# A change to a kernel

A Trainium2 kernel in raw Bass. Each change is traced through the code before it is run; then its result is given, and at the end why.

## The inputs

From the reference program:

~~~python
kernel_name = 'mk_flamingo_gated_d1_seqx_r4_f274e8'
~~~

The reference program's inputs, by name, type and shape:

~~~text
x: float32 [4, 512, 256]
ctx_1024: float32 [4, 512, 256]
g_xattn: float32 [1]
g_ffn: float32 [1]
L0_xattn_igate_kernel: float32 [768, 4]
L0_xattn_igate_bias: float32 [4]
L0_xattn_fgate_kernel: float32 [768, 4]
L0_xattn_fgate_bias: float32 [4]
L0_xattn_outnorm_scale: float32 [256]
L0_ffn_gate_w: float32 [9, 256]
L0_ffn_dyn_gate_w: float32 [8, 128, 256]
L0_ffn_dyn_up_w: float32 [8, 128, 256]
L0_ffn_dyn_down_w: float32 [8, 256, 128]
L0_ffn_sh_gate_w: float32 [1, 512, 256]
L0_ffn_sh_up_w: float32 [1, 512, 256]
L0_ffn_sh_down_w: float32 [1, 256, 512]
~~~

## The kernel

This version passes the check below. Parts that the changes do not touch are left out, as marked.

~~~python
import concourse.bass as bass
from concourse import mybir
from contextlib import ExitStack
def gated_mlstm_moe_block(nc, A, out):
    fp32, f32r, bf16, i32 = (mybir.dt.float32, mybir.dt.float32r, mybir.dt.bfloat16, mybir.dt.int32)
    ALU = mybir.AluOpType
    ACT = mybir.ActivationFunctionType
    AX = mybir.AxisListType
    P = 128
    B, SEQ, HD = 4, 512, 256
    NH, DH = 4, 64
    DA = DH + 1
    NC = SEQ // P
    NT = B * NC
    T = B * SEQ
    KH = HD // P
    E, EI = 8, 128
    SI = 512
    IC = SI // P
    CAP = 320
    EJ = 3
    EROWS = [128, 128, 64]
# ... lines 23 to 28 stand in the diff
    with ctx:
        def sb(name, shape, dt=fp32):
            return ctx.enter_context(nc.sbuf_tensor(name, shape, dt))
        def sem(name):
            return ctx.enter_context(nc.semaphore(name))
        def bank(name):
            return ctx.enter_context(nc.psum_tensor(name, [P, 512], fp32))
        def order(h):
            return (h % 2) * 2 + h // 2
        def bc(ap, axis, n):
            ap = ap.unsqueeze(axis)
            shape = list(ap.shape)
            shape[axis] = n
            return ap.to_broadcast(shape)
        xs = sb("xs", [P, NT, HD])
        v_aug = sb("v_aug", [P, NT, NH, DA])
        kT = sb("kT", [P, KH, T])
        qT = sb("qT", [P, KH, T])
        x2T = sb("x2T", [P, KH, T])
        normed = sb("normed", [P, 2, NC, HD])
        wgu_sh = sb("wgu_sh", [P, 2, KH, SI])
        wd_sh = sb("wd_sh", [P, IC, HD])
        wgu_dyn = sb("wgu_dyn", [P, 2, E, KH, EI])
# ... lines 52 to 58 stand in the diff
        out_scale = sb("out_scale", [P, HD])
        ident = sb("ident", [P, P])
# ... lines 61 to 64 left out
        iota1 = sb("iota1", [P, P], bf16)
# ... lines 66 to 76 left out
        m_half = sb("m_half", [P, 16])
# ... lines 78 to 86 stand in the diff
        dr = sb("dr", [P, NC, NH, P], f32r)
        u_t = sb("u_t", [P, NC, B, NH])
        w_t = sb("w_t", [P, NC, B, NH])
        n_t = sb("n_t", [P, NC, B, NH])
# ... lines 91 to 100 stand in the diff
        st_s = sb("st_s", [P, 16])
# ... lines 102 to 104 left out
        mean = sb("mean", [P, 16])
        var_eps = sb("var_eps", [P, 16])
        rstd = sb("rstd", [P, 16])
        den = sb("den", [P, 16])
# ... lines 109 to 114 stand in the diff
        lsh = sb("lsh", [P, NC, E])
# ... lines 116 to 123 left out
        before = sb("before", [P, NC, E])
# ... lines 125 to 135 left out
        t9 = sb("t9", [P, NC, E + 1])
        e9 = sb("e9", [P, NC, E + 1])
# ... lines 138 to 140 left out
        pk = sb("pk", [P, NC * E])
        onehot = sb("onehot", [P, NC * E, P], bf16)
        val = sb("val", [P, NT * E, NV], bf16)
# ... lines 144 to 146 left out
        slot_w = sb("slot_w", [P, E * EJ])
# ... lines 148 to 154 stand in the diff
        xg = k_flat[:, 0:n_xg].rearrange("p (r j h) -> p r j h", r=XR, j=EJ)
        xgT = k_flat[:, n_xg:n_xg + 2 * KH * CAP].rearrange("p (r k s) -> p r k s", r=2, k=KH)
        ys = q_flat[:, 0:n_ys].rearrange("p (r j h) -> p r j h", r=YR, j=EJ)
        act_d = q_flat[:, n_ys:n_ys + 2 * CAP].rearrange("p (r s) -> p r s", r=2)
# ... lines 159 to 177 stand in the diff
        small_in = sem("small_in")
        w_sh_in = sem("w_sh_in")
        w_dyn_in = sem("w_dyn_in")
        pool_step, dve_step, act_step = sem("pool_step"), sem("dve_step"), sem("act_step")
# ... lines 182 to 185 left out
        gate_w_ready = sem("gate_w_ready")
# ... lines 187 to 194 stand in the diff
        cols_psum, cols_ready = sem("cols_psum"), sem("cols_ready")
        d_psum, dexp_ready = sem("d_psum"), sem("dexp_ready")
        scores_psum = sem("scores_psum")
        c_ready, far_ready, near_psum = sem("c_ready"), sem("far_ready"), sem("near_psum")
# ... lines 199 to 212 stand in the diff
        slots_ready = sem("slots_ready")
# ... lines 214 to 220 left out
        @block.sync
# ... lines 222 to 235 stand in the diff
                    sp.dma_start(out_v[b - 1], xs[:, (b - 1) * NC:b * NC, :]).then_inc(o_stored[b - 1], 16)
            sp.wait_ge(o_ready, NC * B)
            sp.dma_start(out_v[B - 1], xs[:, (B - 1) * NC:B * NC, :]).then_inc(o_stored[B - 1], 16)
            for b in range(B):
                sp.wait_ge(x2_stored[b], 16)
                sp.wait_ge(o_stored[b], 16)
            sp.wait_ge(added, 16 * E * EJ)
        @block.gpsimd
        def _(pool):
            done = [0]
            def step(ins):
                done[0] += 1
                ins.then_inc(pool_step, 1)
                pool.wait_ge(pool_step, done[0])
# ... lines 250 to 265 left out
            pool.affine_select(out=tri_b[:, :], in_=tri_b[:, :], compare_op=ALU.is_ge, fill=0.0, base=0,
                               pattern=[[1, P]], channel_multiplier=-1)
            pool.affine_select(out=causal_b[:, :, :], in_=causal_b[:, :, :], compare_op=ALU.is_ge, fill=NEG, base=0,
                               pattern=[[0, NH], [1, P]], channel_multiplier=-1)
            pool.affine_select(out=tri_e[:, :, :], in_=tri_e[:, :, :], compare_op=ALU.is_gt, fill=0.0, base=0,
# ... lines 271 to 280 stand in the diff
                pool.tensor_tensor(rstd[:, 0:m], var_eps[:, 0:m], m_half[:, 0:m], ALU.pow).then_inc(signal, 1)
# ... lines 282 to 287 left out
            def add_x(b):
                pool.wait_ge(z_ready, b + 1)
                if b == 0:
                    pool.wait_ge(tanh_ready, 1)
                z = heads[:, b % 2, :, :, 0:DH]
# ... lines 293 to 310 stand in the diff
            def gather(e):
                if e >= XR:
                    pool.wait_ge(xgT_psum, e - XR + 1)
                for j in range(EJ):
                    pool.indirect_dma_start(
                        out=xg[0:EROWS[j], e % XR, j, :], out_offset=None, in_=x2_dram[:, :],
                        in_offset=bass.IndirectOffsetOnAxis(ap=slot_g[0:EROWS[j], e * EJ + j:e * EJ + j + 1], axis=0),
                        bounds_check=T - 1, oob_is_err=False).then_inc(gathered[e % XR], 16)
# ... lines 319 to 340 left out
        def _(act):
            done = [0]
            def step(ins):
                done[0] += 1
# ... lines 345 to 360 stand in the diff
            act.activation(n_row[:, :], mld[:, :], ACT.Exp, scale=-1.0)
# ... lines 362 to 368 left out
            act.wait_ge(small_in, 16 * 5)
            act.activation(tanh_g[:, :], g_pair[:, :], ACT.Tanh).then_inc(tanh_ready, 1)
            def decay(n):
                act.wait_ge(d_psum, n + 1)
# ... lines 373 to 378 stand in the diff
                    act.copy(x2T[:, k, b * SEQ:(b + 1) * SEQ], t_ps[:, :]).then_inc(x2T_ready, 1)
            def copy_route(b):
                act.wait_ge(route_psum, b + 1)
                if b >= 2:
# ... lines 383 to 411 stand in the diff
                    act.wait_ge(du_psum, e - 1)
                act.copy(xgT[:, e % 2, 0, :], s0_ps[:, 0:CAP])
                act.copy(xgT[:, e % 2, 1, :], d_ps[:, 0:CAP]).then_inc(xgT_ready, 1)
# ... lines 415 to 423 left out
            for e in range(E + 1):
                if e < E:
# ... lines 426 to 429 left out
                    act.activation(sig[:, e % 2, 0:CAP], g_ps[:, 0:CAP], ACT.Tanh, scale=0.5).then_inc(dsig_ready, 1)
                if e >= 1:
                    weigh(e - 1)
# ... lines 433 to 439 stand in the diff
                        pe.wait_ge(qT_act if k == 0 else qT_dve, b)
                    for c in range(NC):
# ... lines 442 to 464 stand in the diff
                    pe.transpose(dst[:, c * P:(c + 1) * P], row[:, c * P:(c + 1) * P], ident[:, :])
            pe.wait_ge(decsel_ready, 1)
            pe.matmul(y_ps[:, 0:B * 2 * NC], par_sel[:, :], dec_sel[:, :, :, :].rearrange("p b a c -> p (b a c)"),
# ... lines 468 to 474 stand in the diff
                tok = slice(n * P, (n + 1) * P)
# ... lines 476 to 484 left out
                for h in range(NH):
                    g = slice(DH * (h % 2), DH * (h % 2) + DH)
                    i = h // 2
                    last = pe.matmul(qk_ps[h % 2][:, i * P:(i + 1) * P], kT[g, i, tok], qT[g, i, tok],
# ... lines 489 to 498 stand in the diff
                    pe.wait_ge(c_ready, n + 1)
                    pe.wait_ge(state_ready, n + 1)
# ... lines 501 to 505 left out
                if n + 1 < NT:
                    pe.wait_ge(uv_ready, n + 2)
                    for h in range(NH):
                        g = slice(DH * (h % 2), DH * (h % 2) + DH)
                        last = pe.matmul(kv_ps[g, h // 2, :], v_aug[:, n + 1, h, 0:DH], uv[:, (n + 1) % 2, h, :],
# ... lines 511 to 517 stand in the diff
                    if k >= 1:
                        pe.wait_ge(x2T_ready, KH * b + k)
                    for c in range(NC):
                        last = pe.transpose(t_ps[:, c * P:(c + 1) * P], normed[:, b % 2, c, k * P:(k + 1) * P],
                                            ident[:, :])
                    last.then_inc(x2T_psum, 1)
# ... lines 524 to 531 left out
            def count(b):
# ... lines 533 to 539 left out
# ... lines 540 to 545 stand in the diff
                        m = c * E + e
                        last = pe.matmul(slots_ps[:, e * EJ * NV:(e + 1) * EJ * NV], onehot[:, m, :],
                                         val_j[:, m, :, :].rearrange("p j v -> p (j v)"),
# ... lines 549 to 567 stand in the diff
                    last = pe.matmul(y_ps[:, 0:HD], act_sh[:, b % 2, i, c * P:(c + 1) * P], wd_sh[:, i, :],
                                     start=(i == 0), stop=(i == IC - 1))
                last.then_inc(y_psum, 1)
            for it in range(B + 3):
                for j in range(NC):
# ... lines 573 to 592 stand in the diff
# ... lines 593 to 627 left out
        def _(dve):
            done = [0]
            def step(ins):
                done[0] += 1
                ins.then_inc(dve_step, 1)
                dve.wait_ge(dve_step, done[0])
            def variance(m, width, eps, ready):
# ... lines 635 to 639 left out
# ... lines 640 to 645 stand in the diff
                    last = dve.bn_stats(st[:, c, :], xs[:, b * NC + c, :])
# ... lines 647 to 650 left out
                if b >= 2:
                    dve.wait_ge(qT_psum, KH * (b - 1))
                for c in range(NC):
# ... lines 654 to 663 stand in the diff
# ... lines 664 to 672 left out
# ... lines 673 to 698 stand in the diff
            dve.tensor_tensor(mld[:, :], cs[:, :], m_row[:, :], ALU.add)
            dve.tensor_scalar(negm[:, :], m_row[:, :], -1.0, None, ALU.mult).then_inc(mrow_ready, 1)
# ... lines 701 to 730 left out
            def decay_scores(n):
# ... lines 732 to 736 left out
                for a in range(2):
                    m = slice(a * 2 * P, (a + 1) * 2 * P)
                    last = dve.scalar_tensor_tensor(out=cmat[:, n % 2, m], in0=qk_ps[a], scalar=QSCALE,
# ... lines 740 to 748 stand in the diff
            def new_state(n):
                b, c = divmod(n, NC)
                dve.wait_ge(near_psum, n + 1)
# ... lines 752 to 764 stand in the diff
# ... lines 765 to 773 left out
            def head_stats(b):
# ... lines 775 to 788 left out
# ... lines 789 to 801 stand in the diff
                    last = dve.bn_stats(st[:, c, :], xs[:, b * NC + c, :])
                step(last)
                variance(NC, HD, 1e-5, None)
# ... lines 805 to 816 stand in the diff
# ... lines 817 to 819 left out
                dve.tensor_tensor(lsh[:, :, :], lg, bc(lmax[:, :], 2, E), ALU.subtract).then_inc(lsh_ready, 1)
# ... lines 821 to 862 left out
            def capacity(b):
                dve.wait_ge(csum_psum, b + 1)
                dve.tensor_copy(pos[:, :, :], csum_ps).then_inc(csum_read, 1)
                dve.wait_ge(csum_read, b + 1)
                step(dve.tensor_scalar(l9[:, :, 0:E], pos[:, :, :], float(CAP), None, ALU.is_le))
                step(dve.tensor_tensor(keep9[:, :, 0:E], l9[:, :, 0:E], valid[:, :, :], ALU.mult))
                step(dve.tensor_scalar(l9[:, :, :], keep9[:, :, :], -NEG, NEG, ALU.mult, ALU.add))
# ... lines 870 to 875 stand in the diff
                step(dve.scalar_tensor_tensor(out=tile_j[:, :], in0=pf, scalar=float(2 * P), in1=tile_j[:, :],
# ... lines 877 to 884 stand in the diff
                dve.tensor_reduce(rsum[:, :], e9[:, :, :], AX.X, ALU.add)
                step(dve.tensor_reduce(sdyn[:, :], e9[:, :, 0:E], AX.X, ALU.add))
                step(dve.reciprocal(rsum[:, :], rsum[:, :]))
                step(dve.tensor_scalar(rsum[:, :], rsum[:, :], half_gf[:, :], None, ALU.mult))
                dve.tensor_tensor(w_shared[:, b * NC:(b + 1) * NC], e9[:, :, E], rsum[:, :], ALU.mult)
                step(dve.tensor_tensor(sdyn[:, :], sdyn[:, :], rsum[:, :], ALU.mult))
                step(dve.tensor_tensor(rw[:, :, :], rw[:, :, :], bc(sdyn[:, :], 2, E), ALU.mult))
                step(dve.tensor_tensor(rw[:, :, :], rw[:, :, :], kf, ALU.mult))
                rf = rw[:, :, :].rearrange("p c e -> p (c e)")
                vb = val[:, b * NC * E:(b + 1) * NC * E, :]
                if b >= 1:
                    dve.wait_ge(slots_psum, b)
                step(dve.tensor_copy(vb[:, :, 2], rf))
                step(dve.tensor_tensor(res[:, :], rf, vb[:, :, 2], ALU.subtract))
                step(dve.tensor_copy(vb[:, :, 3], res[:, :]))
                step(dve.tensor_tensor(res[:, :], res[:, :], vb[:, :, 3], ALU.subtract))
# ... lines 901 to 924 stand in the diff
                dve.scalar_tensor_tensor(out=xs[:, n, :], in0=y_ps[:, 0:HD], scalar=w_shared[:, n:n + 1],
                                         in1=xs[:, n, :], op0=ALU.mult, op1=ALU.add).then_inc(o_ready, 1)
# ... lines 927 to 955 stand in the diff
# ... lines 956 to 972 left out
def kernel(**inputs):
# ... lines 974 to 976 left out
    a = {k: np.asarray(v) for k, v in inputs.items()}
# ... lines 978 to 1006 stand in the diff
~~~

## The check

Each version is built for the chip and then run in the instruction-level simulator with its race detector on. The run must end, and the outputs must be finite and agree with the reference within bounds. A version can fail by a data race, a semaphore race, a deadlock, NaN or inf, wrong values, a read of memory that it has not written, or a refusal by the build. The simulator fills memory that was never written with NaN and refuses most reads of bytes that still belong to an earlier tile.

## Change 1, to the kernel above

~~~diff
--- before.py
+++ after.py
@@ -23,6 +23,8 @@
     NV = 5
     XR, YR = 3, 2
     EMPTY = 4096.0
+    HS = SEQ // 2
+    NG = IC * 2
     QSCALE = float(DH) ** -0.5
     NEG = -1.0e30
     ctx = ExitStack()
@@ -52,7 +54,8 @@
         wd_dyn = sb("wd_dyn", [P, E, HD])
         w_route = sb("w_route", [P, KH, E + 1])
         w_gates = sb("w_gates", [P, 3 * KH, 2 * NH])
-        b_gates = sb("b_gates", [P, 2 * NH])
+        b_rows = sb("b_rows", [P, 2])
+        w_rows = sb("w_rows", [P, 2 * KH, 2, 8, NH])
         g_pair = sb("g_pair", [P, 2])
         tanh_g = sb("tanh_g", [P, 2])
         half_gf = sb("half_gf", [P, 1])
@@ -78,9 +81,9 @@
         act_sh = sb("act_sh", [P, 2, IC, SEQ])
         fmin, fabs, fexp, u_row, w_row, n_row, av, av_lo = (act_sh[:, i // IC, i % IC, :] for i in range(2 * IC))
         ones_row, av_hi = fexp, fabs.bitcast(f32r)
-        a_row = sb("a_row", [P, SEQ])
+        sig = sb("sig", [P, 2, SEQ])
+        a_row, negm = sig[:, 0, :], sig[:, 1, :]
         m_row = sb("m_row", [P, SEQ])
-        negm = sb("negm", [P, SEQ])
         dec_row = sb("dec_row", [P, NC])
         dec_sel = sb("dec_sel", [P, B, 2, NC])
         dl = sb("dl", [P, SEQ], f32r)
@@ -91,10 +94,10 @@
         dec_t = sb("dec_t", [P, B, 2, NC])
         dexp = sb("dexp", [P, 2, NH * P])
         cmat = sb("cmat", [P, 2, NH * P])
-        gate_tok = dexp[:, :, :].rearrange("p q (c r) -> p q c r", c=NC)
+        gi_row, gf_row = dexp[:, 0, :], dexp[:, 1, :]
         cs, mld = cmat[:, 0, :], cmat[:, 1, :]
         uv = sb("uv", [P, 2, NH, DA])
-        state = sb("state", [P, 2, 2, DA])
+        state = sb("state", [P, 2, 2, 2 * DA])
         far = sb("far", [P, 2, NH, DA])
         heads = sb("heads", [P, 2, NC, NH, DA])
         st = sb("st", [P, 16, 6])
@@ -109,6 +112,9 @@
         rden = sb("rden", [P, 16])
         rden2 = sb("rden2", [P, 16])
         hscale = sb("hscale", [P, 16])
+        hshift = sb("hshift", [P, 16])
+        scale2 = sb("scale2", [P, NC])
+        shift2 = sb("shift2", [P, NC])
         logit = sb("logit", [P, 2, NC, E + 1])
         lmax = sb("lmax", [P, NC])
         labs = sb("labs", [P, NC, E])
@@ -148,7 +154,6 @@
         slot_id = sb("slot_id", [P, E * EJ])
         slot_s = sb("slot_s", [P, E * EJ], i32)
         slot_g = sb("slot_g", [P, E * EJ], i32)
-        sig = sb("sig", [P, 2, SEQ])
         k_flat = kT[:, :, :].rearrange("p k t -> p (k t)")
         q_flat = qT[:, :, :].rearrange("p k t -> p (k t)")
         n_xg, n_ys = XR * EJ * HD, YR * EJ * HD
@@ -159,19 +164,21 @@
         s0_ps, s1_ps, d_ps, h_ps, t_ps, g_ps, u_ps, y_ps = (
             bank(s) for s in ("s0_ps", "s1_ps", "d_ps", "h_ps", "t_ps", "g_ps", "u_ps", "y_ps"))
         qk_ps = [s_[:, 0:2 * P] for s_ in (s0_ps, s1_ps)]
-        far_ps = [s_[:, 2 * P:2 * P + 2 * DA].rearrange("p (i d) -> p i d", i=2) for s_ in (s0_ps, s1_ps)]
+        far_ps = [s_[:, 2 * P:2 * P + 2 * DA] for s_ in (s0_ps, s1_ps)]
         kv_ps = h_ps[:, NH * DA:NH * DA + 2 * DA].rearrange("p (a d) -> p a d", a=2)
+        gate_ps = [g_ps, u_ps, y_ps, h_ps]
+        gu_ps = [g_ps, u_ps]
         near_ps = h_ps[:, 0:NH * DA].rearrange("p (h d) -> p h d", h=NH)
         route_ps = t_ps[:, 0:NC * (E + 1)].rearrange("p (c e) -> p c e", c=NC)
         csum_ps = t_ps[:, 64:64 + NC * E].rearrange("p (c e) -> p c e", c=NC)
         slots_ps = t_ps[:, 128:128 + E * EJ * NV]
         x2_dram = nc.dram_tensor("x2_rows", (T, HD), fp32, kind="Internal").ap()
-        x_v = A["x"].rearrange("(b c p) h -> b p c h", c=NC, p=P)
-        v_v = A["ctx"].rearrange("(n p) (h d) -> n p h d", p=P, h=NH)
+        x_v = A["x"].rearrange("p (b c) h -> b p c h", c=NC)
+        v_v = A["ctx"].rearrange("p (b c) (h d) -> b p (c h) d", c=NC, h=NH)
         kT_v = A["ctxT"].rearrange("(k p) (b s) -> b p k s", p=P, s=SEQ)
-        x2_v = x2_dram.rearrange("(b c p) h -> b p c h", c=NC, p=P)
-        out_v = out.rearrange("b (c p) h -> b p c h", p=P)
-        out_rows = out.rearrange("b s h -> (b s) h")
+        x2_v = x2_dram.rearrange("(p b c) h -> b p c h", c=NC, b=B)
+        out_v = out.rearrange("p (b c) h -> b p c h", c=NC)
+        out_rows = out.rearrange("p n h -> (p n) h")
         x_in = [sem(f"x_in{b}") for b in range(B)]
         k_in = sem("k_in")
         v_in = sem("v_in")
@@ -187,8 +194,8 @@
         var1_ready, rstd1_ready = sem("var1_ready"), sem("rstd1_ready")
         q_ready = sem("q_ready")
         qT_psum, qT_act, qT_dve = sem("qT_psum"), sem("qT_act"), sem("qT_dve")
-        gates_psum, gates_tok, gates_rows = sem("gates_psum"), sem("gates_tok"), sem("gates_rows")
-        fabs_ready, softplus_ready = sem("fabs_ready"), sem("softplus_ready")
+        gates_psum, gf_ready, gi_ready = sem("gates_psum"), sem("gf_ready"), sem("gi_ready")
+        softplus_ready = sem("softplus_ready")
         mrow_ready, exps_ready = sem("mrow_ready"), sem("exps_ready")
         drows_ready = sem("drows_ready")
         decsel_ready = sem("decsel_ready")
@@ -199,14 +206,16 @@
         uv_ready, state_ready, heads_ready = sem("uv_ready"), sem("state_ready"), sem("heads_ready")
         hvar_ready, hrstd_ready, z_ready, x1_ready = (
             sem("hvar_ready"), sem("hrstd_ready"), sem("z_ready"), sem("x1_ready"))
+        hscale_ready, scale2_ready = sem("hscale_ready"), sem("scale2_ready")
         var2_ready, rstd2_ready, x2_ready = sem("var2_ready"), sem("rstd2_ready"), sem("x2_ready")
         x2T_psum, x2T_ready = sem("x2T_psum"), sem("x2T_ready")
         route_psum, route_read = sem("route_psum"), sem("route_read")
         lsh_ready, ex_ready = sem("lsh_ready"), sem("ex_ready")
         valid_ready, csum_psum, csum_read = sem("valid_ready"), sem("csum_psum"), sem("csum_read")
         t9_ready, e9_ready = sem("t9_ready"), sem("e9_ready")
+        pk_ready, val_ready = sem("pk_ready"), sem("val_ready")
         onehot_ready, slots_psum, slots_read = sem("onehot_ready"), sem("slots_psum"), sem("slots_read")
-        g_psum, u_psum, sig_ready, act_ready = sem("g_psum"), sem("u_psum"), sem("sig_ready"), sem("act_ready")
+        gu_psum, sig_ready, act_ready = sem("gu_psum"), sem("sig_ready"), sem("act_ready")
         y_psum, o_ready = sem("y_psum"), sem("o_ready")
         x2_stored = [sem(f"x2_stored{b}") for b in range(B)]
         o_stored = [sem(f"o_stored{b}") for b in range(B)]
@@ -222,14 +231,16 @@
         def _(sp):
             for b in range(B):
                 sp.dma_start(xs[:, b * NC:(b + 1) * NC, :], x_v[b]).then_inc(x_in[b], 16)
-            for b in range(B):
                 sp.dma_start(kT[:, :, b * SEQ:(b + 1) * SEQ], kT_v[b]).then_inc(k_in, 16)
+            for b in range(B):
+                sp.dma_start(v_aug[:, b * NC:(b + 1) * NC, :, 0:DH].rearrange("p c h d -> p (c h) d"),
+                             v_v[b]).then_inc(v_in, 16)
             sp.dma_start(wgu_sh[:, :, :, :], A["wgu_sh"]).then_inc(w_sh_in, 16)
             sp.dma_start(wd_sh[:, :, :], A["wd_sh"]).then_inc(w_sh_in, 16)
             sp.dma_start(wgu_dyn[:, :, :, :, :], A["wgu_dyn"]).then_inc(w_dyn_in, 16)
             sp.dma_start(wd_dyn[:, :, :], A["wd_dyn"]).then_inc(w_dyn_in, 16)
             for b in range(B):
-                sp.wait_ge(x2_ready, NC * (b + 1))
+                sp.wait_ge(x2_ready, b + 1)
                 sp.dma_start(x2_v[b], normed[:, b % 2, :, :]).then_inc(x2_stored[b], 16)
                 if b >= 1:
                     sp.wait_ge(o_ready, NC * b)
@@ -271,10 +282,10 @@
                                pattern=[[1, E], [-1, E]], channel_multiplier=0)
             pool.iota(iota1[:, :], pattern=[[1, P]], base=1, channel_multiplier=0,
                       allow_small_or_imprecise_dtypes=True)
-            pool.iota(val[:, :, 0:1], pattern=[[0, NT * E], [0, 1]], base=0, channel_multiplier=1,
+            pool.iota(val[:, :, 0:1], pattern=[[0, NT * E], [0, 1]], base=-int(EMPTY), channel_multiplier=NT,
                       allow_small_or_imprecise_dtypes=True)
-            pool.iota(val[:, :, 1:2].rearrange("p (n e) v -> p n (e v)", e=E), pattern=[[P, NT], [0, E]],
-                      base=-int(EMPTY), channel_multiplier=0,
+            pool.iota(val[:, :, 1:2].rearrange("p (n e) v -> p n (e v)", e=E), pattern=[[1, NT], [0, E]],
+                      base=0, channel_multiplier=0,
                       allow_small_or_imprecise_dtypes=True).then_inc(consts_ready, 1)
             def rsqrt(m, ready, count, signal):
                 pool.wait_ge(ready, count)
@@ -293,18 +304,27 @@
                 xb = xs[:, b * NC:(b + 1) * NC, :].rearrange("p c (h d) -> p c h d", h=NH)
                 step(pool.tensor_tensor(z, z, bc(out_scale[:, :].rearrange("p (h d) -> p h d", h=NH), 1, NC), ALU.mult))
                 pool.tensor_tensor(xb, z, xb, ALU.add).then_inc(x1_ready, 1)
+            def one_hots(b):
+                pool.wait_ge(pk_ready, b + 1)
+                if b >= 1:
+                    pool.wait_ge(slots_psum, b)
+                for m in range(NC * E):
+                    last = pool.tensor_scalar(onehot[:, m, :], iota1[:, :], pk[:, m:m + 1], None, ALU.is_equal)
+                last.then_inc(onehot_ready, 1)
             for b in range(B):
                 rsqrt(NC, var1_ready, b + 1, rstd1_ready)
             pool.wait_ge(cols_ready, 1)
-            pool.wait_ge(v_in, 16 * NT)
+            pool.wait_ge(v_in, 16 * B)
             pool.wait_ge(ones_ready, 1)
-            for n in range(NT + NC):
+            for n in range(NT + 2 * NC):
                 if n < NT:
                     scaled_v(n)
-                if n >= NC and n % NC == 0:
+                if n >= 2 * NC and n % NC == 2:
+                    one_hots(n // NC - 2)
+                if NC <= n < NT + NC and n % NC == 0:
                     b = n // NC - 1
                     rsqrt(NC * NH, hvar_ready, b + 1, hrstd_ready)
-                if n >= NC and n % NC == 1:
+                if NC <= n < NT + NC and n % NC == 1:
                     b = n // NC - 1
                     add_x(b)
                     rsqrt(NC, var2_ready, b + 1, rstd2_ready)
@@ -345,16 +365,18 @@
                 ins.then_inc(act_step, 1)
                 act.wait_ge(act_step, done[0])
             act.dma_start(w_gates[:, :, :], A["w_gates"]).then_inc(small_in, 16)
-            act.dma_start(b_gates[:, :], A["b_gates"].partition_broadcast(P)).then_inc(small_in, 16)
+            act.dma_start(b_rows[:, :], A["b_rows"]).then_inc(small_in, 16)
             act.dma_start(g_pair[:, :], A["g_pair"].partition_broadcast(P)).then_inc(small_in, 16)
             act.dma_start(out_scale[:, :], A["out_scale"].partition_broadcast(P)).then_inc(small_in, 16)
             act.dma_start(w_route[:, :, :], A["w_route"]).then_inc(small_in, 16)
-            for n in range(NT):
-                act.dma_start(v_aug[:, n, :, 0:DH], v_v[n]).then_inc(v_in, 16)
             for b in range(B):
                 act.wait_ge(qT_psum, 2 * b + 1)
                 act.copy(qT[:, 0, b * SEQ:(b + 1) * SEQ], s0_ps[:, :]).then_inc(qT_act, 1)
-            act.wait_ge(fabs_ready, 1)
+            for b in range(B):
+                act.wait_ge(gates_psum, b + 1)
+                act.copy(gf_row[32 * b:32 * b + 32, :], gate_ps[b][32:64, :]).then_inc(gf_ready, 1)
+            act.wait_ge(gf_ready, B)
+            step(act.activation(fabs[:, :], gf_row[:, :], ACT.Abs, bias=b_rows[:, 1:2]))
             step(act.activation(fexp[:, :], fabs[:, :], ACT.Exp, scale=-1.0))
             act.activation(fabs[:, :], fexp[:, :], ACT.Ln, bias=1.0).then_inc(softplus_ready, 1)
             act.wait_ge(mrow_ready, 1)
@@ -373,6 +395,22 @@
                 if n >= 2:
                     act.wait_ge(c_ready, n - 1)
                 act.activation(dexp[:, n % 2, :], d_ps[:, :], ACT.Exp).then_inc(dexp_ready, 1)
+            def norm_heads(b):
+                hb = heads[:, b % 2, :, :, :].rearrange("p c h d -> p (c h) d")
+                act.wait_ge(hscale_ready, b + 1)
+                for g in range(NC * NH):
+                    last = act.activation(hb[:, g, 0:DH], hb[:, g, 0:DH], ACT.Identity, scale=hscale[:, g:g + 1],
+                                          bias=hshift[:, g:g + 1])
+                last.then_inc(z_ready, 1)
+            def norm_rows(b):
+                act.wait_ge(scale2_ready, b + 1)
+                if b >= 2:
+                    act.wait_ge(x2_stored[b - 2], 16)
+                    act.wait_ge(x2T_psum, KH * (b - 1))
+                for c in range(NC):
+                    last = act.activation(normed[:, b % 2, c, :], xs[:, b * NC + c, :], ACT.Identity,
+                                          scale=scale2[:, c:c + 1], bias=shift2[:, c:c + 1])
+                last.then_inc(x2_ready, 1)
             def copy_x2T(b):
                 for k in range(KH):
                     act.wait_ge(x2T_psum, KH * b + k + 1)
@@ -383,29 +421,34 @@
                     act.wait_ge(t9_ready, b - 1)
                 act.copy(logit[:, b % 2, :, :], route_ps).then_inc(route_read, 1)
             def gate_sigmoid(b, i):
-                m = IC * b + i
-                act.wait_ge(g_psum, m + 1)
+                m = NG * b + i
+                act.wait_ge(gu_psum, m + 1)
                 if m >= 2:
                     act.wait_ge(act_ready, m - 1)
-                act.activation(sig[:, m % 2, :], g_ps[:, :], ACT.Tanh, scale=0.5).then_inc(sig_ready, 1)
+                act.activation(sig[:, m % 2, 0:HS], gu_ps[m % 2][:, 0:HS], ACT.Tanh, scale=0.5).then_inc(sig_ready, 1)
             for it in range(B + 3):
                 for j in range(NC):
                     n = NC * it + j
+                    b = it - 2
                     if it < B:
                         decay(n)
+                    if 2 <= it <= B + 1:
+                        gate_sigmoid(b, 2 * j)
+                    if 1 <= it <= B and j == 0:
+                        norm_heads(it - 1)
                     if 1 <= it <= B and j == 2:
+                        norm_rows(it - 1)
+                    if 1 <= it <= B and j == 3:
                         copy_x2T(it - 1)
-                    if 1 <= it <= B and j == 3:
                         copy_route(it - 1)
                     if 2 <= it <= B + 1:
-                        b = it - 2
+                        if j == 1:
+                            act.wait_ge(t9_ready, b + 1)
+                            act.activation(e9[:, :, :], t9[:, :, :], ACT.Exp).then_inc(e9_ready, 1)
+                        gate_sigmoid(b, 2 * j + 1)
                         if j == 0:
                             act.wait_ge(lsh_ready, b + 1)
                             act.activation(ex[:, :, :], lsh[:, :, :], ACT.Exp).then_inc(ex_ready, 1)
-                        if j == 2:
-                            act.wait_ge(t9_ready, b + 1)
-                            act.activation(e9[:, :, :], t9[:, :, :], ACT.Exp).then_inc(e9_ready, 1)
-                        gate_sigmoid(b, j)
             def copy_xgT(e):
                 act.wait_ge(xgT_psum, e + 1)
                 if e >= 2:
@@ -433,7 +476,14 @@
         @block.tensor
         def _(pe):
             pe.wait_ge(consts_ready, 1)
-            for b in range(B):
+            pe.wait_ge(gate_w_ready, 1)
+            pe.wait_ge(k_in, 16 * B)
+            def gates_k(b):
+                for m in range(KH):
+                    pe.matmul(gate_ps[b][0:64, :], w_rows[:, KH + m, :, :, :].rearrange("p q j h -> p (q j h)"),
+                              kT[:, m, b * SEQ:(b + 1) * SEQ], start=(m == 0), stop=False)
+            for b in range(B):
+                gates_k(b)
                 pe.wait_ge(q_ready, b + 1)
                 for k, dst in ((0, s0_ps), (1, d_ps)):
                     if b >= 1:
@@ -442,23 +492,13 @@
                         last = pe.transpose(dst[:, c * P:(c + 1) * P], normed[:, b % 2, c, k * P:(k + 1) * P],
                                             ident[:, :])
                     last.then_inc(qT_psum, 1)
-            pe.wait_ge(gate_w_ready, 1)
-            pe.wait_ge(k_in, 16 * B)
             for b in range(B):
                 pe.wait_ge(qT_act, b + 1)
                 pe.wait_ge(qT_dve, b + 1)
-                for n in range(b * NC, (b + 1) * NC):
-                    s = slice(n * P, (n + 1) * P)
-                    for m in range(2 * KH):
-                        src = qT if m < KH else kT
-                        last = pe.matmul(t_ps[:, n * 2 * NH:(n + 1) * 2 * NH], src[:, m % KH, s], w_gates[:, m, :],
-                                         start=(m == 0), stop=(m == 2 * KH - 1))
-            last.then_inc(gates_psum, 1)
-            pe.wait_ge(gates_tok, 1)
-            for q, dst in ((1, u_ps), (0, g_ps)):
-                for c in range(NC):
-                    last = pe.transpose(dst[:, c * P:(c + 1) * P], gate_tok[:, q, c, :], ident[:, :])
-                last.then_inc(gates_rows, 1)
+                for m in range(KH):
+                    last = pe.matmul(gate_ps[b][0:64, :], w_rows[:, m, :, :, :].rearrange("p q j h -> p (q j h)"),
+                                     qT[:, m, b * SEQ:(b + 1) * SEQ], start=False, stop=(m == KH - 1))
+                last.then_inc(gates_psum, 1)
             pe.wait_ge(exps_ready, 1)
             for row, dst, c0 in ((u_row, s0_ps, 0), (w_row, d_ps, 1), (n_row, h_ps, 0)):
                 for c in range(c0, NC):
@@ -468,7 +508,7 @@
                       start=True, stop=True).then_inc(cols_psum, 1)
             pe.wait_ge(drows_ready, 1)
             pe.wait_ge(cols_ready, 1)
-            pe.wait_ge(v_in, 16 * NT)
+            pe.wait_ge(v_in, 16 * B)
             pe.wait_ge(ones_ready, 1)
             def scores(n):
                 b, c = divmod(n, NC)
@@ -489,10 +529,8 @@
                                      start=True, stop=True)
                 if c > 0:
                     pe.wait_ge(state_ready, n)
-                    for h in range(NH):
-                        g = slice(DH * (h % 2), DH * (h % 2) + DH)
-                        last = pe.matmul(far_ps[h % 2][:, h // 2, :], qT[g, h // 2, tok],
-                                         state[g, (n - 1) % 2, h // 2, :], start=True, stop=True)
+                    for i in range(2):
+                        last = pe.matmul(far_ps[i], qT[:, i, tok], state[:, (n - 1) % 2, i, :], start=True, stop=True)
                 last.then_inc(scores_psum, 1)
             def near(n):
                 if n >= 0:
@@ -511,7 +549,7 @@
                                          start=True, stop=True)
                 last.then_inc(near_psum, 1)
             def transpose_x2(b):
-                pe.wait_ge(x2_ready, NC * (b + 1))
+                pe.wait_ge(x2_ready, b + 1)
                 if b >= 1:
                     pe.wait_ge(csum_read, b)
                 for k in range(KH):
@@ -540,6 +578,7 @@
                 pe.matmul(csum_ps, tri_b[:, :], valid_b[:, :, :], start=False, stop=True).then_inc(csum_psum, 1)
             def list_slots(b):
                 pe.wait_ge(onehot_ready, b + 1)
+                pe.wait_ge(val_ready, EJ * (b + 1))
                 pe.wait_ge(route_read, min(b + 2, B))
                 for e in range(E):
                     for c in range(NC):
@@ -549,19 +588,19 @@
                                          start=(c == 0), stop=(c == NC - 1))
                 last.then_inc(slots_psum, 1)
             def gate_up(b, i):
-                m = IC * b + i
-                s = slice(b * SEQ, (b + 1) * SEQ)
+                m = NG * b + i
+                s = slice(b * SEQ + (i % 2) * HS, b * SEQ + (i % 2 + 1) * HS)
                 if m == 0:
                     pe.wait_ge(w_sh_in, 32)
-                for w, dst, signal in ((0, g_ps, g_psum), (1, u_ps, u_psum)):
-                    if m >= 1:
-                        pe.wait_ge(act_ready, m)
+                if m >= 2:
+                    pe.wait_ge(act_ready, m - 1)
+                for w in range(2):
                     for k in range(KH):
-                        last = pe.matmul(dst[:, :], wgu_sh[:, w, k, i * P:(i + 1) * P], x2T[:, k, s],
-                                         start=(k == 0), stop=(k == KH - 1))
-                    last.then_inc(signal, 1)
+                        last = pe.matmul(gu_ps[m % 2][:, w * HS:(w + 1) * HS], wgu_sh[:, w, k, (i // 2) * P:(i // 2 + 1) * P],
+                                         x2T[:, k, s], start=(k == 0), stop=(k == KH - 1))
+                last.then_inc(gu_psum, 1)
             def down(b, c):
-                pe.wait_ge(act_ready, IC * (b + 1))
+                pe.wait_ge(act_ready, NG * (b + 1))
                 if b * NC + c >= 1:
                     pe.wait_ge(o_ready, b * NC + c)
                 for i in range(IC):
@@ -573,20 +612,22 @@
                     n = NC * it + j
                     if it < B:
                         scores(n)
+                    if 2 <= it <= B + 1:
+                        gate_up(it - 2, 2 * j)
                     if n <= NT:
                         near(n - 1)
+                    if 1 <= it <= B and j == 3:
+                        transpose_x2(it - 1)
                     if 2 <= it <= B + 1:
+                        gate_up(it - 2, 2 * j + 1)
                         if j == 1:
                             count(it - 2)
-                        gate_up(it - 2, j)
-                    if 1 <= it <= B and j == 2:
-                        transpose_x2(it - 1)
+                    if 3 <= it <= B + 2:
+                        down(it - 3, j)
                     if 1 <= it <= B and j == 3:
                         route(it - 1)
                     if 2 <= it <= B + 1 and j == 3:
                         list_slots(it - 2)
-                    if 3 <= it <= B + 2:
-                        down(it - 3, j)
             def spread(e):
                 pe.wait_ge(gathered[e % XR], 16 * EJ * (e // XR + 1))
                 if e >= 1:
@@ -640,6 +681,14 @@
                 step(dve.scalar_tensor_tensor(out=st_d2[:, 0:m], in0=st_d[:, 0:m], scalar=0.25, in1=st_d[:, 0:m],
                                               op0=ALU.mult, op1=ALU.mult))
             dve.memset(v_aug[:, :, :, DH:DA].rearrange("p n h d -> p (n h d)"), 1.0).then_inc(ones_ready, 1)
+            dve.memset(state[:, :, :, :].rearrange("p r i d -> p (r i d)"), 0.0)
+            dve.wait_ge(small_in, 16 * 5)
+            for m in range(KH):
+                for q in range(2):
+                    wq, wk, wv = (bc(w_gates[:, m + KH * i, q * NH:(q + 1) * NH], 1, 8) for i in range(3))
+                    dve.tensor_copy(w_rows[:, m, q, :, :], wq)
+                    last = dve.tensor_tensor(w_rows[:, KH + m, q, :, :], wk, wv, ALU.add)
+            last.then_inc(gate_w_ready, 1)
             for b in range(B):
                 dve.wait_ge(x_in[b], 16)
                 for c in range(NC):
@@ -654,10 +703,6 @@
                     last = dve.tensor_scalar(normed[:, b % 2, c, :], xs[:, b * NC + c, :], mean[:, c:c + 1],
                                              rstd[:, c:c + 1], ALU.subtract, ALU.mult)
                 last.then_inc(q_ready, 1)
-                if b == 0:
-                    dve.wait_ge(small_in, 16 * 5)
-                    dve.tensor_tensor(w_gates[:, KH:2 * KH, :], w_gates[:, KH:2 * KH, :], w_gates[:, 2 * KH:3 * KH, :],
-                                      ALU.add).then_inc(gate_w_ready, 1)
                 dve.wait_ge(qT_psum, KH * b + 2)
                 dve.tensor_copy(qT[:, 1, b * SEQ:(b + 1) * SEQ], d_ps[:, :]).then_inc(qT_dve, 1)
             dve.wait_ge(consts_ready, 1)
@@ -673,26 +718,17 @@
             step(dve.tensor_tensor(parity[:, :], head_of[:, 0:2], head_of[:, 2:4], ALU.add))
             for a in range(2):
                 dve.tensor_copy(par_sel[:, a * DH:(a + 1) * DH], parity[:, a:a + 1].to_broadcast([P, DH]))
-            dve.wait_ge(gates_psum, 1)
-            gp = t_ps[:, 0:NT * 2 * NH].rearrange("p (b c q h) -> p c q b h", c=NC, q=2, h=NH)
-            for c in range(NC):
-                for q in range(2):
-                    last = dve.tensor_tensor(
-                        gate_tok[:, q, c, :].rearrange("p (b j h) -> p b j h", j=8, h=NH),
-                        bc(gp[:, c, q, :, :], 2, 8),
-                        bc(bc(b_gates[:, q * NH:(q + 1) * NH], 1, 8), 1, B), ALU.add)
-            last.then_inc(gates_tok, 1)
-            dve.wait_ge(gates_rows, 1)
-            dve.tensor_scalar(fmin[:, :], u_ps[:, :], 0.0, None, ALU.min)
-            step(dve.tensor_copy(w_row[:, :], u_ps[:, :]))
-            dve.scalar_tensor_tensor(out=fabs[:, :], in0=w_row[:, :], scalar=-1.0, in1=w_row[:, :],
-                                     op0=ALU.mult, op1=ALU.max).then_inc(fabs_ready, 1)
+            for b in range(B):
+                dve.wait_ge(gf_ready, b + 1)
+                dve.tensor_copy(gi_row[32 * b:32 * b + 32, :], gate_ps[b][0:32, :]).then_inc(gi_ready, 1)
+            dve.wait_ge(gi_ready, B)
+            dve.tensor_scalar(fmin[:, :], gf_row[:, :], b_rows[:, 1:2], 0.0, ALU.add, ALU.min)
             dve.wait_ge(softplus_ready, 1)
             dve.memset(ones_row[:, :], 1.0)
             step(dve.tensor_tensor(fmin[:, :], fmin[:, :], fabs[:, :], ALU.subtract))
             step(dve.tensor_tensor_scan(cs[:, :], ones_row[:, :], fmin[:, :], 0.0, ALU.mult, ALU.add))
-            dve.wait_ge(gates_rows, 2)
-            step(dve.tensor_tensor(a_row[:, :], g_ps[:, :], cs[:, :], ALU.subtract))
+            step(dve.scalar_tensor_tensor(out=a_row[:, :], in0=gi_row[:, :], scalar=b_rows[:, 0:1], in1=cs[:, :],
+                                          op0=ALU.add, op1=ALU.subtract))
             step(dve.tensor_tensor_scan(m_row[:, :], ones_row[:, :], a_row[:, :], -3.0e38, ALU.mult, ALU.max))
             dve.tensor_tensor(dec_row[:, 1:NC], m_row[:, P - 1:(NC - 1) * P:P], m_row[:, 2 * P - 1:NC * P:P],
                               ALU.subtract)
@@ -740,9 +776,10 @@
                                                     in1=dexp[:, n % 2, m], op0=ALU.mult, op1=ALU.mult)
                 last.then_inc(c_ready, 1)
                 if c > 0:
-                    for a in range(2):
-                        last = dve.tensor_tensor(far[:, n % 2, a:NH:2, :], far_ps[a], bc(w_t[:, c, b, a:NH:2], 2, DA),
-                                                 ALU.mult)
+                    for i in range(2):
+                        last = dve.tensor_tensor(far[:, n % 2, 2 * i:2 * i + 2, :],
+                                                 far_ps[i].rearrange("p (h d) -> p h d", h=2),
+                                                 bc(w_t[:, c, b, 2 * i:2 * i + 2], 2, DA), ALU.mult)
                     last.then_inc(far_ready, 1)
                 else:
                     dve.memset(far[:, n % 2, :, :], 0.0).then_inc(far_ready, 1)
@@ -752,13 +789,18 @@
                 if n >= 2:
                     dve.wait_ge(scores_psum, n)
                 if c == 0 or c == NC - 1:
-                    dve.tensor_copy(state[:, n % 2, :, :], kv_ps).then_inc(state_ready, 1)
+                    for a in range(2):
+                        g, d = slice(DH * a, DH * a + DH), slice(DA * a, DA * a + DA)
+                        last = dve.tensor_copy(state[g, n % 2, :, d], kv_ps[g, :, :])
+                    last.then_inc(state_ready, 1)
                 else:
                     dve.wait_ge(state_ready, n)
-                    for a in range(2):
-                        last = dve.scalar_tensor_tensor(
-                            out=state[:, n % 2, a, :], in0=state[:, (n - 1) % 2, a, :], scalar=dec_t[:, b, a, c:c + 1],
-                            in1=kv_ps[:, a, :], op0=ALU.mult, op1=ALU.add)
+                    for i in range(2):
+                        for a in range(2):
+                            g, d = slice(DH * a, DH * a + DH), slice(DA * a, DA * a + DA)
+                            last = dve.scalar_tensor_tensor(
+                                out=state[g, n % 2, i, d], in0=state[g, (n - 1) % 2, i, d],
+                                scalar=dec_t[g, b, i, c:c + 1], in1=kv_ps[g, i, :], op0=ALU.mult, op1=ALU.add)
                     last.then_inc(state_ready, 1)
             def join(n):
                 b, c = divmod(n, NC)
@@ -789,13 +831,12 @@
                 step(dve.tensor_tensor(st_v[:, :], st_v[:, :], rden2[:, :], ALU.mult))
                 dve.tensor_scalar(var_eps[:, :], st_v[:, :], 1e-6, None, ALU.add).then_inc(hvar_ready, 1)
             def head_norm(b):
-                hb = heads[:, b % 2, :, :, :].rearrange("p c h d -> p (c h) d")
                 dve.wait_ge(hrstd_ready, b + 1)
+                if b >= 1:
+                    dve.wait_ge(z_ready, b)
                 step(dve.tensor_tensor(hscale[:, :], rstd[:, :], rden[:, :], ALU.mult))
-                for g in range(NC * NH):
-                    last = dve.tensor_scalar(hb[:, g, 0:DH], hb[:, g, 0:DH],
-                                             mean[:, g:g + 1], hscale[:, g:g + 1], ALU.subtract, ALU.mult)
-                last.then_inc(z_ready, 1)
+                dve.scalar_tensor_tensor(out=hshift[:, :], in0=mean[:, :], scalar=-1.0, in1=hscale[:, :],
+                                         op0=ALU.mult, op1=ALU.mult).then_inc(hscale_ready, 1)
             def norm2_stats(b):
                 dve.wait_ge(x1_ready, b + 1)
                 for c in range(NC):
@@ -805,12 +846,11 @@
                 dve.tensor_tensor(var_eps[:, 0:NC], st_v[:, 0:NC], st_d2[:, 0:NC], ALU.add).then_inc(var2_ready, 1)
             def norm2(b):
                 dve.wait_ge(rstd2_ready, b + 1)
-                if b >= 2:
-                    dve.wait_ge(x2_stored[b - 2], 16)
-                    dve.wait_ge(x2T_psum, KH * (b - 1))
-                for c in range(NC):
-                    dve.tensor_scalar(normed[:, b % 2, c, :], xs[:, b * NC + c, :], mean[:, c:c + 1],
-                                      rstd[:, c:c + 1], ALU.subtract, ALU.mult).then_inc(x2_ready, 1)
+                if b >= 1:
+                    dve.wait_ge(x2_ready, b)
+                dve.tensor_copy(scale2[:, :], rstd[:, 0:NC])
+                dve.scalar_tensor_tensor(out=shift2[:, :], in0=mean[:, 0:NC], scalar=-1.0, in1=rstd[:, 0:NC],
+                                         op0=ALU.mult, op1=ALU.mult).then_inc(scale2_ready, 1)
             def choose(b):
                 lg = logit[:, b % 2, :, 0:E]
                 pq = "p (c i) j -> p c i j"
@@ -870,6 +910,8 @@
                 step(dve.tensor_tensor(l9[:, :, :], l9[:, :, :], logit[:, b % 2, :, :], ALU.add))
                 step(dve.tensor_reduce(lmax[:, :], l9[:, :, :], AX.X, ALU.max))
                 dve.tensor_tensor(t9[:, :, :], l9[:, :, :], bc(lmax[:, :], 2, E + 1), ALU.subtract).then_inc(t9_ready, 1)
+                if b >= 1:
+                    dve.wait_ge(onehot_ready, b)
                 kf = keep9[:, :, 0:E]
                 pf = pos[:, :, :].rearrange("p c e -> p (c e)")
                 step(dve.tensor_scalar(tile_j[:, :], pf, float(P), None, ALU.is_gt))
@@ -877,8 +919,8 @@
                                               op0=ALU.is_gt, op1=ALU.add))
                 step(dve.scalar_tensor_tensor(out=pk[:, :], in0=tile_j[:, :], scalar=-float(P), in1=pf,
                                               op0=ALU.mult, op1=ALU.add))
-                step(dve.tensor_tensor(pk[:, :].rearrange("p (c e) -> p c e", c=NC),
-                                       pk[:, :].rearrange("p (c e) -> p c e", c=NC), kf, ALU.mult))
+                dve.tensor_tensor(pk[:, :].rearrange("p (c e) -> p c e", c=NC),
+                                  pk[:, :].rearrange("p (c e) -> p c e", c=NC), kf, ALU.mult).then_inc(pk_ready, 1)
             def weights(b):
                 kf = keep9[:, :, 0:E]
                 dve.wait_ge(e9_ready, b + 1)
@@ -901,24 +943,22 @@
                 step(dve.tensor_copy(vb[:, :, 4], res[:, :]))
                 for j in range(EJ):
                     dve.scalar_tensor_tensor(out=val_j[:, :, j, :], in0=bc(tile_j[:, :], 2, NV), scalar=float(j),
-                                             in1=vb, op0=ALU.is_equal, op1=ALU.mult)
-                for m in range(NC * E):
-                    last = dve.tensor_scalar(onehot[:, m, :], iota1[:, :], pk[:, m:m + 1], None, ALU.is_equal)
-                last.then_inc(onehot_ready, 1)
+                                             in1=vb, op0=ALU.is_equal,
+                                             op1=ALU.mult).then_inc(val_ready, 1)
             def add_slots(b):
                 dve.wait_ge(slots_psum, b + 1)
                 sf = slots[:, :, :, :].rearrange("p e j v -> p (e j v)")
                 dve.tensor_tensor(sf, sf, slots_ps, ALU.add).then_inc(slots_read, 1)
                 dve.wait_ge(slots_read, b + 1)
             def silu_mul(b, i):
-                m = IC * b + i
+                m = NG * b + i
                 dve.wait_ge(sig_ready, m + 1)
                 if b >= 2 and i == 0:
                     dve.wait_ge(y_psum, NC * (b - 1))
-                step(dve.scalar_tensor_tensor(out=sig[:, m % 2, :], in0=sig[:, m % 2, :], scalar=1.0, in1=g_ps[:, :],
-                                              op0=ALU.add, op1=ALU.mult))
-                dve.wait_ge(u_psum, m + 1)
-                dve.tensor_tensor(act_sh[:, b % 2, i, :], sig[:, m % 2, :], u_ps[:, :], ALU.mult).then_inc(act_ready, 1)
+                step(dve.scalar_tensor_tensor(out=sig[:, m % 2, 0:HS], in0=sig[:, m % 2, 0:HS], scalar=1.0,
+                                              in1=gu_ps[m % 2][:, 0:HS], op0=ALU.add, op1=ALU.mult))
+                dve.tensor_tensor(act_sh[:, b % 2, i // 2, (i % 2) * HS:(i % 2 + 1) * HS], sig[:, m % 2, 0:HS],
+                                  gu_ps[m % 2][:, HS:2 * HS], ALU.mult).then_inc(act_ready, 1)
             def shared_out(b, c):
                 n = b * NC + c
                 dve.wait_ge(y_psum, n + 1)
@@ -927,29 +967,31 @@
             for it in range(B + 3):
                 for j in range(NC):
                     n = NC * it + j
+                    b = it - 2
                     if it < B:
                         decay_scores(n)
                     if 1 <= n <= NT:
                         join(n - 1)
                     if it < B:
                         new_state(n)
+                    if 2 <= it <= B + 1:
+                        silu_mul(b, 2 * j)
                     if 1 <= it <= B:
                         if j == 0:
                             head_stats(it - 1)
                             head_norm(it - 1)
-                        if j == 1:
+                        if j == 2:
                             norm2_stats(it - 1)
                             norm2(it - 1)
                     if 2 <= it <= B + 1:
                         if j == 0:
-                            choose(it - 2)
+                            choose(b)
                         if j == 1:
-                            capacity(it - 2)
-                        if j == 2:
-                            weights(it - 2)
-                        silu_mul(it - 2, j)
+                            capacity(b)
+                            weights(b)
+                        silu_mul(b, 2 * j + 1)
                         if j == 3:
-                            add_slots(it - 2)
+                            add_slots(b)
                     if 3 <= it <= B + 2:
                         shared_out(it - 3, j)
                     if it == B + 1 and j == 3:
@@ -978,29 +1020,29 @@
     P, KH = 128, 2
     def lay(t):
         return np.ascontiguousarray(t)
-    x = a["x"].reshape(2048, 256)
-    ctx = a["ctx_1024"].reshape(2048, 256)
+    x = a["x"].reshape(16, P, 256).transpose(1, 0, 2)
+    ctx = a["ctx_1024"].reshape(16, P, 256).transpose(1, 0, 2)
     sh = np.stack([a["L0_ffn_sh_gate_w"][0], a["L0_ffn_sh_up_w"][0]])
     dyn = np.stack([a["L0_ffn_dyn_gate_w"], a["L0_ffn_dyn_up_w"]])
     gates = np.concatenate([a["L0_xattn_igate_kernel"], a["L0_xattn_fgate_kernel"]], axis=1)
     laid = {
         "x": lay(x),
         "ctx": lay(ctx),
-        "ctxT": lay(ctx.T),
+        "ctxT": lay(a["ctx_1024"].reshape(2048, 256).T),
         "wgu_sh": lay(sh.reshape(2, 512, KH, P).transpose(3, 0, 2, 1)),
         "wd_sh": lay(a["L0_ffn_sh_down_w"][0].reshape(256, 4, P).transpose(2, 1, 0)),
         "wgu_dyn": lay(dyn.reshape(2, 8, P, KH, P).transpose(4, 0, 1, 3, 2)),
         "wd_dyn": lay(a["L0_ffn_dyn_down_w"].transpose(2, 0, 1)),
         "w_route": lay(a["L0_ffn_gate_w"].reshape(9, KH, P).transpose(2, 1, 0)),
         "w_gates": lay(gates.reshape(3 * KH, P, 8).transpose(1, 0, 2)),
-        "b_gates": lay(np.concatenate([a["L0_xattn_igate_bias"], a["L0_xattn_fgate_bias"]])),
+        "b_rows": lay(np.tile(np.stack([a["L0_xattn_igate_bias"], a["L0_xattn_fgate_bias"]], axis=1), (32, 1))),
         "g_pair": lay(np.concatenate([a["g_xattn"], a["g_ffn"]])),
         "out_scale": lay(a["L0_xattn_outnorm_scale"]),
     }
     nc = bacc.Bacc("TRN2", target_bir_lowering=False, num_devices=1)
     fp32 = mybir.dt.float32
     aps = {k: nc.dram_tensor(f"in_{k}", v.shape, fp32, kind="ExternalInput").ap() for k, v in laid.items()}
-    out = nc.dram_tensor("out_rows", (4, 512, 256), fp32, kind="ExternalOutput").ap()
+    out = nc.dram_tensor("out_rows", (P, 16, 256), fp32, kind="ExternalOutput").ap()
     gated_mlstm_moe_block(nc, aps, out)
     r = run(nc, [{f"in_{k}": v for k, v in laid.items()}], core_ids=[0])
-    return r.results[0]["out_rows"]
+    return r.results[0]["out_rows"].transpose(1, 0, 2).reshape(4, 512, 256)
~~~

### Trace

1. The diff in order.
- Constants: HS=256, NG=8.
- Buffers: b_gates becomes b_rows [P,2]. w_rows [P,4,2,8,4] is new. sig moves up, and a_row and negm now alias it. dexp now carries gi_row and gf_row. state is [P,2,2,130]. hshift, scale2 and shift2 are new.
- PSUM: far_ps is 130 flat columns of s0/s1. gate_ps is g, u, y, h. gu_ps is g, u.
- DRAM views become partition-major, with x2 rows numbered p*16+n.
- Semaphores: gf_ready, gi_ready, hscale_ready, scale2_ready, pk_ready, val_ready and gu_psum are new. fabs_ready, gates_tok, gates_rows, g_psum and u_psum go.
- SP: k loads are interleaved with x, and v moves to four DMAs. x2_ready counts per b.
- Pool: new val iotas, one_hots, and a loop to NT+2*NC.
- ACT: gf copies, Abs, norm_heads, norm_rows, and half-width tanh.
- PE: gates straight into rows, block-diagonal far, half-width gate_up, and a new slot order.
- DVE: w_rows and the state memset; the gate prologue; far and state; hshift; norm2; pk; val_j; silu_mul; norm2_stats moves from j==1 to j==2.
- Host: new layouts and output transpose.

2. Loads. SP issues B v DMAs, so v_in ends at 64, and PE and Pool wait 16*B=64. k_in is waited at 64. small_in still has five DMAs, and DVE waits 80 before w_rows. Each shared count is waited only at its full total, so partial increments cannot satisfy it early. The v destination merges c (step 260) with h (step 65), since 4*65=260. The source merges 256 with 64.

3. Row ids. The first iota gives 16p-4096 and the second gives n. The sum for token tile n is 16p+n-4096. x2_v "(p b c)" places (p,n) at 16p+n, and out_rows does the same. The host undoes it with transpose(1,0,2). The values -4096+16p are multiples of 16 with magnitude at most 4096, so bf16's 8 significant bits hold them; n is at most 15.

4. Gate matmuls. Output rows are q*32+j*4+h, 64 in all. gates_k(b) runs k with start at m==0, and the q part follows with start=False. Does anything clear the bits between them? The interleaved transposes write only s0_ps and d_ps, so bits in g, u, y and h survive. Partitions 0:64 are two whole quadrants. ACT copies rows 32:64 to 32b:32b+32, and DVE copies 0:32 after gf_ready b+1. Bias row p is h=p%4, matching np.tile. b_rows reaches ACT ordered by small_in → DVE → gate_w_ready → PE → gates_psum.

5. The removed gate block. Waits and orderings that leave: DVE's wait for gates_psum, gates_tok, gates_rows (1 and 2), fabs_ready, and `step(dve.tensor_copy(w_row[:, :], u_ps[:, :]))`. That step came after the write of fmin on DVE, so its dve_step wait also covered fmin.
The new sequence is:
`dve.tensor_scalar(fmin[:, :], gf_row[:, :], b_rows[:, 1:2], 0.0, ALU.add, ALU.min)`, with no increment;
`dve.wait_ge(softplus_ready, 1)`;
`dve.memset(ones_row[:, :], 1.0)`, with no wait;
`step(dve.tensor_tensor(fmin[:, :], fmin[:, :], fabs[:, :], ALU.subtract))`.
The last one reads and rewrites all 512 columns of fmin on every partition.

6. Does softplus_ready order that write? ACT increments it after Abs, Exp and Ln. Abs waits gf_ready B, which ACT itself raises. DVE's increments feeding this stretch, gi_ready among them, are all made before the fmin write, and gi_ready is waited on by DVE. No ACT instruction up to the softplus_ready increment waits for anything after fmin. Hence no semaphore path leads from the tensor_scalar's completion to the subtract.

7. Does the DVE queue order close it? The Trainium skill's Vector engine page says the DRAIN is not a visibility fence: a same-engine read after write needs a semaphore. It also reports that one intervening DVE op removed the stale read on silicon, and the memset is such an op. That is a timing observation, not an ordering edge. The kernel itself guards distant DVE pairs: far is written by DVE with far_ready increments, and state has `dve.wait_ge(state_ready, n)`. A happens-before detector has no edge for fmin. This is an unordered read after write, reached in the prologue.

8. Far and state. `dve.memset(state...)` zeroes the off-diagonal blocks, and DVE waits many times before new_state. Head 2i+a lives in qT partitions 64a, plane i; state[g,·,i,d] matches. Output columns 65a land as far heads 2i+a, and w_t uses the same indices. dec_t[g,b,i,c] keeps plane i. These agree.

9. gate_up and silu. m=0 and m=1 use g and u freely. m=2 waits act_ready 1, which is silu 0. At m=63 it is 62. Both w halves share a bank, but the w=0 sum is complete before w=1's start clears bits. act_sh halves fill [0:256) and [256:512). down waits 8*(b+1).

10. Slot loop across engines. At it=1, j=2, n=6, DVE runs decay_scores(6), join(5), new_state(6), and only then norm2_stats(0). new_state(6) has `dve.wait_ge(near_psum, n + 1)`=7. The calls near(-1)..near(5) make seven, so it needs near(5). near(5) has `pe.wait_ge(uv_ready, n + 2)`=7.

11. Who raises uv_ready to 7? The body of scaled_v is left out, but Pool calls it once per n, and near(14) needs 16=NT, so scaled_v(6) appears to supply 7. At n=5 Pool is in `n % NC == 1`: add_x(0), then `rsqrt(NC, var2_ready, b + 1, rstd2_ready)`, waiting var2_ready 1. That comes from norm2_stats(0), now behind new_state(6). The ring is: Pool waits for DVE, DVE for PE, PE for Pool. With norm2_stats at j==1, DVE needed only scaled_v(5), already issued. This is a deadlock, but it lies in the main loop, after the fmin access.

12. Remaining places. one_hots(b) runs at n%4==2 of it=b+2, after DVE's pk_ready at j==1; pk is next rewritten only after onehot_ready b. list_slots waits val_ready 3(b+1). hshift and scale2 are rewritten only after z_ready b and x2_ready b. These close.

13. Weighing. Two faults stand. The fmin pair has no ordering edge on any schedule and is met first, before the pipelined loop; the detector should name it. If the detector accepts in-order DVE work with an op between, the run would instead stop at n=6 in the three-engine ring. The forecast is a data race on fmin, with deadlock as the alternative.

Verdict before the run: it fails with a data race (chance of passing: 4 in 100).

### Result

The version failed with a data race.

~~~text
RaceCondition: Single-core race (core 0)
READ(act_sh) without proper synchronization with prior op WRITE(act_sh) which is DVE instruction #89, but this READ is only synchronized with DVE instructions through #88.
Prior Instruction I-2133 : DVE TensorScalarPtr wait:S[gi_ready]>=4 out=[dt.float32@act_sh_set:[[4096, 128], [1, 512]]] in=[dt.float32@dexp_set+512:[[1024, 128], [1, 512]], dt.float32@b_rows_set+1:[[2, 128], [1, 1]], 0] op0=AluOpType.add reverse0=False op1=AluOpType.min reverse1=False apply_transpose=False is_tensor_scalar_addr=False is_scalar_tensor_tensor=False is_tensor_tensor_scan=False negate_second_output=False 
Current Instruction I-2136 : DVE TensorTensor out=[dt.float32@act_sh_set:[[4096, 128], [1, 512]]] in=[dt.float32@act_sh_set:[[4096, 128], [1, 512]], dt.float32@act_sh_set+512:[[4096, 128], [1, 512]]] op=AluOpType.subtract  update:S[dve_step]++1
~~~

## Trying a fix

Steps 5 to 7 found it: I-2133 is the `tensor_scalar` writing `fmin`, DVE #89, and I-2136 the subtract reading it. A `dve_step` wait is needed. The three-engine ring of steps 10 and 11 is mended too, by moving Pool's second `rsqrt` one slot later.

~~~diff
--- before.py
+++ after.py
@@ -328,5 +328,6 @@
                     b = n // NC - 1
                     add_x(b)
-                    rsqrt(NC, var2_ready, b + 1, rstd2_ready)
+                if NC <= n < NT + NC and n % NC == 2:
+                    rsqrt(NC, var2_ready, n // NC, rstd2_ready)
             def gather(e):
                 if e >= XR:
@@ -723,5 +724,5 @@
                 dve.tensor_copy(gi_row[32 * b:32 * b + 32, :], gate_ps[b][0:32, :]).then_inc(gi_ready, 1)
             dve.wait_ge(gi_ready, B)
-            dve.tensor_scalar(fmin[:, :], gf_row[:, :], b_rows[:, 1:2], 0.0, ALU.add, ALU.min)
+            step(dve.tensor_scalar(fmin[:, :], gf_row[:, :], b_rows[:, 1:2], 0.0, ALU.add, ALU.min))
             dve.wait_ge(softplus_ready, 1)
             dve.memset(ones_row[:, :], 1.0)
~~~

`step` makes DVE wait for the `fmin` write before the subtract. Pool now issues `scaled_v(6)` before it waits for `var2_ready`, so `near(5)` and `new_state(6)` can finish and `norm2_stats(0)` can follow. The counts stay 1 to 4, at n = 6, 10, 14 and 18. `one_hots` precedes the moved call but needs only DVE's slot j==1 and older slots. Left-out bodies could still hide another race, so a pass is likely but not certain. Chance of passing: 77 in 100.

The patched version passed the check.

The run confirms that the `step` around the `fmin` write cures the race: it adds a completion wait (the patched version was not run on a chip). No run tested the Pool hunk alone, and it rests on the left-out body of `scaled_v`, so the ring is not proven. The full change stays. Wrapping the `ones_row` memset in `step` would also mend the race, since that wait would cover the earlier write too (not run).

## Why change 1 failed

The deciding rule comes from the message and the Trainium skill's Vector engine page: DVE order and DRAIN do not make a same-engine read after write safe. Before the change, the `step` on the copy into `w_row` covered the earlier write, and so did `fabs_ready`, through ACT and `softplus_ready`. That page also measured that one intervening DVE op removes the stale read, so on a chip this pair is likely harmless (not run), though a measurement is not an ordering guarantee.

The trace in hindsight. The trace's forecast was right. Steps 5 to 7 decided it, with the exact pair and the removed `step`.

Step 9 is false: "At m=63 it is 62". `m = NG * b + i` ends at 8*3+7 = 31, where the wait is `act_ready` 30.

Steps 10 and 11 recount correctly, but the ring rests on the left-out body of `scaled_v`. The failing run stopped earlier, so this deadlock was never shown by a run.

The result settles step 13's doubt: the detector does not accept an op in between as ordering.

To carry over. When a change removes a DVE instruction whose completion was waited for, by `step` or through another engine, list the earlier increment-free DVE writes that the wait also covered. Check that a waited completion, their own or that of a later DVE instruction, or an explicit drain still orders each of them before its next read or overwrite.
